# A change to a kernel

A Trainium2 kernel in Tile. Each change is traced through the code before it is run; then its result is given, and at the end why.

## The inputs

From the reference program:

~~~python
kernel_name = 'mk_conv_seq_d4_conv_nhwc64_106bd7'
~~~

The reference program's inputs, by name, type and shape:

~~~text
x: float32 [4, 64, 64, 64]
L0_conv_Wq: float32 [64, 64]
L0_conv_bq: float32 [64]
L0_conv_Wk: float32 [64, 64]
L0_conv_bk: float32 [64]
L0_conv_Wv: float32 [64, 64]
L0_conv_bv: float32 [64]
L0_conv_gamma: float32 [1]
L1_conv_ln1_g: float32 [64]
L1_conv_ln1_b: float32 [64]
L1_conv_pw1_w: float32 [64, 256]
L1_conv_pw1_b: float32 [256]
L1_conv_dw_w: float32 [3, 3, 1, 256]
L1_conv_dw_b: float32 [256]
L1_conv_sca_w: float32 [128, 128]
L1_conv_sca_b: float32 [128]
L1_conv_pw2_w: float32 [128, 64]
L1_conv_pw2_b: float32 [64]
L1_conv_beta: float32 [1, 1, 1, 64]
L1_conv_ln2_g: float32 [64]
L1_conv_ln2_b: float32 [64]
L1_conv_pw3_w: float32 [64, 256]
L1_conv_pw3_b: float32 [256]
L1_conv_pw4_w: float32 [128, 64]
L1_conv_pw4_b: float32 [64]
L1_conv_gamma: float32 [1, 1, 1, 64]
L3_conv_g_W: float32 [64, 32]
L3_conv_g_b: float32 [32]
L3_conv_phi_W: float32 [64, 32]
L3_conv_phi_b: float32 [32]
L3_conv_theta_W: float32 [64, 32]
L3_conv_theta_b: float32 [32]
L3_conv_w_W: float32 [32, 64]
L3_conv_w_b: float32 [64]
L3_conv_gamma: float32 [64]
L3_conv_beta: float32 [64]
~~~

## The kernel

This version passes the check below. Parts that the changes do not touch are left out, as marked.

~~~python
from contextlib import ExitStack
import concourse.bass as bass
import concourse.tile as tile
from concourse import mybir
from concourse.masks import make_identity
from concourse._compat import with_exitstack
F32 = mybir.dt.float32
AF = mybir.ActivationFunctionType
ALU = mybir.AluOpType
AX = mybir.AxisListType
PSUM = bass.MemoryType.PSUM
@with_exitstack
def general_path(ctx: ExitStack, tc: tile.TileContext, a: dict, out: bass.AP):
    nc = tc.nc
    B, H, W, C = a["x"].shape
    N = H * W
    assert (B, H, W, C) == (4, 64, 64, 64)
    EPS1, EPS3 = 1e-6, 1e-3
    const = ctx.enter_context(tc.tile_pool(name="const", bufs=1))
    keep = ctx.enter_context(tc.tile_pool(name="keep", bufs=1))
    big = ctx.enter_context(tc.tile_pool(name="big", bufs=3))
    xp = ctx.enter_context(tc.tile_pool(name="xp", bufs=3))
    wk = ctx.enter_context(tc.tile_pool(name="wk", bufs=8))
    vp = ctx.enter_context(tc.tile_pool(name="vp", bufs=1))
    sm = ctx.enter_context(tc.tile_pool(name="sm", bufs=3))
    pp = ctx.enter_context(tc.tile_pool(name="pp", bufs=2, space=PSUM))
    pa = ctx.enter_context(tc.tile_pool(name="pa", bufs=2, space=PSUM))
    def new_ps():
        return pp.tile([128, 1024], F32, tag="ps", name="ps")
    def new_acc():
        return pa.tile([128, 1024], F32, tag="acc", name="acc")
    def new_wk():
        return wk.tile([128, 1024], F32, tag="wk", name="wk")
    def new_big():
        return big.tile([128, 66 * 66], F32, tag="big", name="big")
    def new_x():
        return xp.tile([128, 32 * 65], F32, tag="x", name="x")[:, 0:2048]
    def new_xp():
        t = xp.tile([128, 32 * 65], F32, tag="x", name="x")
        return t.rearrange("p (w h) -> p w h", h=65)
    mm = nc.tensor.matmul
    act = nc.scalar.activation
    stt = nc.vector.scalar_tensor_tensor
    xr = keep.tile([128, 2, N], F32, name="xr")
    wy = keep.tile([128, 2, W, C], F32, name="wy")
# ... lines 46 to 50 left out
    ident = const.tile([128, 128], F32, name="ident")
    make_identity(nc, ident)
    jmat = const.tile([128, 128], F32, name="jmat")
# ... lines 54 to 56 left out
    cmat = const.tile([128, 128], F32, name="cmat")
    nc.vector.tensor_sub(cmat, ident, jmat)
    bnmat = const.tile([128, 128], F32, name="bnmat")
    nc.gpsimd.memset(bnmat, 1.0 / (B * N))
    ones = const.tile([128, 64], F32, name="ones")
    nc.gpsimd.memset(ones, 1.0)
    eps1 = const.tile([128, 1], F32, name="eps1")
    nc.gpsimd.memset(eps1, EPS1)
    eps3 = const.tile([128, 1], F32, name="eps3")
# ... lines 66 to 83 left out
    rows = const.tile([n_rows, 128], F32, name="rows")
# ... lines 85 to 97 left out
    vec = const.tile([128, n_rows], F32, name="vec")
    ps = new_ps()
# ... lines 100 to 104 left out
    def V(nm, i=0, lo=0, hi=128):
        k = col[nm] + i
        return vec[lo:hi, k : k + 1]
    gam0 = const.tile([128, 1], F32, name="gam0")
# ... lines 109 to 111 left out
    def bcast_rows(nm):
        n = a[nm].shape[0]
        t = const.tile([128, n], F32, name="bc_" + nm)
        nc.gpsimd.dma_start(
            out=t, in_=a[nm].rearrange("(o n) -> o n", o=1).to_broadcast([128, n])
        )
        return t
# ... lines 119 to 123 left out
    def load2(nm):
        n = a[nm].shape[1]
        t = const.tile([128, n], F32, name="w_" + nm)
        for d in range(2):
            nc.gpsimd.dma_start(out=t[64 * d : 64 * d + 64, :], in_=a[nm])
        return t
# ... lines 130 to 133 left out
    def doubled(nm):
        n = a[nm].shape[1]
        t = const.tile([128, 2, 64], F32, name="d_" + nm)
        if n < 64:
            nc.gpsimd.memset(t, 0.0)
        for d in range(2):
            for e in range(2):
                nc.gpsimd.dma_start(out=t[64 * d : 64 * d + 64, e, 0:n], in_=a[nm])
        return t.rearrange("p e n -> p (e n)")
# ... lines 143 to 146 left out
    sca = const.tile([128, 128], F32, name="sca")
    nc.gpsimd.dma_start(out=sca, in_=a["L1_conv_sca_w"])
    pw2 = const.tile([128, C], F32, name="pw2")
    nc.gpsimd.dma_start(out=pw2, in_=a["L1_conv_pw2_w"])
    pw4 = const.tile([128, C], F32, name="pw4")
    nc.gpsimd.dma_start(out=pw4, in_=a["L1_conv_pw4_w"])
    www = const.tile([128, 65], F32, name="www")
# ... lines 154 to 157 left out
    diag = const.tile([128, 9, 128], F32, name="diag")
    for k in range(9):
        nc.vector.tensor_scalar_mul(diag[:, k, :], ident, V("L1_conv_dw_w", 2 * k))
    pwb = const.tile([128, 2, 2], F32, name="pwb")
# ... lines 162 to 164 left out
        ps = new_ps()
# ... lines 166 to 168 left out
    resb = const.tile([128, 2], F32, name="resb")
# ... lines 170 to 172 left out
        xs = [new_x(), new_x()]
# ... lines 174 to 184 left out
    def tok(x, s, j):
        if len(x.shape) == 3:
            return x[64 * s : 64 * s + 64, bass.ts(j, 8), 0:64]
        return x[64 * s : 64 * s + 64, bass.ts(j, 512)]
    def layer0(x):
# ... lines 190 to 198 left out
        v = vp.tile([128, 32, C], F32, tag="v", name="v")
# ... lines 200 to 214 left out
        acc = [new_acc(), new_acc()]
        before = None
        for t in range(33):
            now = None
            if t < 32:
                e = [new_wk() for _ in range(4)]
                nmx = sm.tile([128, 4], F32, tag="nmx", name="nmx")
                sums = sm.tile([128, 4], F32, tag="sums", name="sums")
                vq = sm.tile([128, 4, C], F32, tag="vq", name="vq")
# ... lines 224 to 248 left out
            if now:
                nm = sm.tile([128, 1], F32, tag="nm", name="nm")
                nc.vector.tensor_reduce(nm, nmx, AX.X, ALU.min)
                wr = sm.tile([128, 4], F32, tag="wr", name="wr")
                act(wr, nmx, AF.Exp, bias=nm, scale=-1.0)
                tot = sm.tile([128, 1], F32, tag="tot", name="tot")
                prod = sm.tile([128, 4], F32, tag="prod", name="prod")
                stt(prod, sums, 1.0, wr, ALU.mult, ALU.mult, accum_out=tot)
                rec = sm.tile([128, 1], F32, tag="rec", name="rec")
# ... lines 258 to 268 left out
    def norm(x, g):
        y = new_xp()
        for j in range(4):
            ps = new_ps()
            xs = x[:, bass.ts(j, 512)]
            mm(ps[:, 0:512], cmat, xs, start=True, stop=True)
            t = new_wk()
            act(t[:, 0:512], ps[:, 0:512], AF.Square)
            mm(ps[:, 512:1024], jmat, t[:, 0:512], start=True, stop=True)
            act(t[:, 512:1024], ps[:, 512:1024], AF.Sqrt, bias=eps1)
            nc.vector.reciprocal(t[:, 0:512], t[:, 512:1024])
            stt(
                y[:, bass.ts(j, 8), 0:64],
                ps[:, 0:512].rearrange("p (w h) -> p w h", h=H),
                g,
                t[:, 0:512].rearrange("p (w h) -> p w h", h=H),
                ALU.mult,
                ALU.mult,
            )
        return y
    def layer1(x):
# ... lines 290 to 316 left out
        ysum = sm.tile([128, 4], F32, tag="ysum", name="ysum")
# ... lines 318 to 347 left out
        ytot = sm.tile([128, 1], F32, tag="ytot", name="ytot")
        nc.vector.tensor_reduce(ytot, ysum, AX.X, ALU.add)
        ps = new_ps()
        mm(ps[:, 0:1], sca, ytot, start=True, stop=True)
        ch = sm.tile([128, 1], F32, tag="ch", name="ch")
        nc.vector.tensor_scalar(ch, ps[:, 0:1], 1.0 / N, V("L1_conv_sca_b"), ALU.mult, ALU.add)
        pw2s = sm.tile([128, C], F32, tag="pw2s", name="pw2s")
# ... lines 355 to 397 left out
    def neg_max(nmr, lhs, rhs, chunks):
        mx = sm.tile([128, 8, 4], F32, tag="mx", name="mx")
# ... lines 400 to 405 left out
        nm = sm.tile([128, 8], F32, tag="nm8", name="nm8")
        nc.vector.tensor_reduce(nm, mx, AX.X, ALU.max, negate=True)
        ps = new_ps()
        nc.tensor.transpose(ps[0:8, 0:128], nm, ident)
        nc.vector.tensor_copy(nmr, ps[0:8, 0:128])
    def layer2(x, b):
# ... lines 412 to 421 left out
        def maxima(ib):
            nmr = sm.tile([8, 128], F32, tag="nmr", name="nmr")
            neg_max(
                nmr,
                lambda r, ic: ko[0:64, bass.ts(ic, 128)],
                lambda r, jc: ko[0:64, bass.ts(jc, 512)],
                range(8 * ib, 8 * ib + 8),
            )
            nc.sync.dma_start(
                out=qm[64:65, bass.ts(ib, 1024)].rearrange("o (t n) -> o t n", t=8), in_=nmr
            )
# ... lines 433 to 480 left out
    def layer3(b):
# ... lines 482 to 502 left out
        gx = vp.tile([128, 32, 33], F32, tag="gx", name="gx")
# ... lines 504 to 519 left out
        def maxima(nb):
            nmr = sm.tile([8, 128], F32, tag="nmr", name="nmr")
# ... lines 522 to 534 left out
        for nb in range(4):
# ... lines 536 to 570 left out
            for r in range(2):
# ... lines 572 to 576 left out
                rec = sm.tile([128, 8], F32, tag="rec8", name="rec8")[p0 : p0 + 64, :]
# ... lines 578 to 584 left out
    xs = None
# ... lines 586 to 592 left out
    def channel_mean(src):
        ps = new_ps()
        for bp in range(2):
            part = sm.tile([128, C], F32, tag="part", name="part")
            nc.vector.tensor_reduce(part, src(bp).rearrange("p w c -> p c w"), AX.X, ALU.add)
            mm(ps[:, 0:C], bnmat, part, start=bp == 0, stop=bp == 1)
        return ps[:, 0:C]
    mean = const.tile([128, C], F32, name="mean")
    nc.vector.tensor_copy(mean, channel_mean(lambda bp: wy[:, bp]))
    def squares(bp):
        nc.vector.tensor_sub(wy[:, bp], wy[:, bp], mean.unsqueeze(1).to_broadcast([128, W, C]))
        t = new_big()[:, 0:N].rearrange("p (w c) -> p w c", c=C)
        act(t, wy[:, bp], AF.Square)
        return t
    scale = const.tile([128, C], F32, name="scale")
    act(scale, channel_mean(squares), AF.Sqrt, bias=eps3)
    nc.vector.reciprocal(scale, scale)
    nc.vector.tensor_mul(scale, scale, gam3)
    for bp in range(2):
        dst = out[2 * bp : 2 * bp + 2].rearrange("b h w c -> (b h) (w c)")
        for g in range(4):
# ... lines 614 to 616 left out
            nc.gpsimd.tensor_add(xv, xv, bet3.unsqueeze(1).to_broadcast([128, 16, C]))
            nc.vector.tensor_mul(wvv, wvv, scale.unsqueeze(1).to_broadcast([128, 16, C]))
            nc.vector.tensor_add(xv, xv, wvv)
            nc.sync.dma_start(out=dst[:, cols], in_=xr[:, bp, cols])
SHIFT0, SHIFT2 = -38.0, -80.0
LO, HI = 1e-26, 1e26
@with_exitstack
def fast_path(ctx: ExitStack, tc: tile.TileContext, a: dict, out: bass.AP, bad):
    nc = tc.nc
    B, H, W, C = a["x"].shape
    N = H * W
    assert (B, H, W, C) == (4, 64, 64, 64)
    EPS1, EPS3 = 1e-6, 1e-3
    const = ctx.enter_context(tc.tile_pool(name="const", bufs=1))
    keep = ctx.enter_context(tc.tile_pool(name="keep", bufs=1))
    big = ctx.enter_context(tc.tile_pool(name="big", bufs=5))
    ep = ctx.enter_context(tc.tile_pool(name="ep", bufs=6))
    tp = ctx.enter_context(tc.tile_pool(name="tp", bufs=2))
    xn = ctx.enter_context(tc.tile_pool(name="xn", bufs=1))
    sm = ctx.enter_context(tc.tile_pool(name="sm", bufs=2))
    pp = ctx.enter_context(tc.tile_pool(name="pp", bufs=3, space=PSUM))
    pa = ctx.enter_context(tc.tile_pool(name="pa", bufs=2, space=PSUM))
    PW = 65
    def new_ps(name="ps"):
        return pp.tile([128, 1024], F32, tag="ps", name=name)
    def new_acc(name="acc"):
        return pa.tile([128, 512], F32, tag="acc", name=name)
    def new_e(name="e"):
        return ep.tile([128, 2048], F32, tag="e", name=name)
    def new_t(name="t"):
        return tp.tile([128, 1024], F32, tag="t", name=name)
    def new_big(name):
        return big.tile([128, 4096], F32, tag="big", name=name)
    def new_pad(name="pad"):
        return big.tile([128, 66 * PW + 2], F32, tag="pad", name=name, bufs=1)
    mm = nc.tensor.matmul
    act = nc.scalar.activation
    stt = nc.vector.scalar_tensor_tensor
    X = keep.tile([128, B, 2048], F32, name="X")
    by_rows = "h (p q w) c -> p h q (w c)"
    rows_x = []
    parts = ((0, 4), (4, 8), (8, 16)), ((0, 8), (8, 16))
    def fetch_x(b, queues):
        if b % 2 == 0:
            fetch_x.both = new_big("xr")
        t = fetch_x.both[:, bass.ts(b % 2, 2048)].rearrange("p (q n) -> p q n", n=128)
        src = a["x"][b].rearrange(by_rows, p=2, q=16)
        for lo, hi in parts[b > 0]:
            for p in range(2):
                queues[p].dma_start(out=t[64 * p : 64 * p + 64, lo:hi], in_=src[p, :, lo:hi])
        rows_x.append(t)
    qk = const.tile([64, 128], F32, name="qk")
    nc.scalar.dma_start(out=qk[:, 0:64], in_=a["L0_conv_Wq"])
    nc.sync.dma_start(out=qk[:, 64:128], in_=a["L0_conv_Wk"])
    bq = const.tile([64, 1], F32, name="bq")
    nc.gpsimd.dma_start(out=bq, in_=a["L0_conv_bq"].rearrange("(n o) -> n o", o=1))
    fetch_x(0, (nc.sync, nc.scalar))
    gam0 = const.tile([128, 1], F32, name="gam0")
# ... lines 675 to 677 left out
    ident = const.tile([128, 128], F32, name="ident")
    make_identity(nc, ident)
    def blocks(nm, weight, n_out, places, width):
        t = const.tile([128, width], F32, name=nm)
        nc.gpsimd.memset(t, 0.0)
        for s, o in places:
            nc.gpsimd.dma_start(out=t[64 * s : 64 * s + 64, o : o + n_out], in_=a[weight])
        return t
    wv = blocks("wv", "L0_conv_Wv", 64, [(0, 0), (1, 64)], 128)
    def bcast_rows(nm):
        n = a[nm].shape[0]
        t = const.tile([128, n], F32, name="bc_" + nm)
        nc.gpsimd.dma_start(
            out=t, in_=a[nm].rearrange("(o n) -> o n", o=1).to_broadcast([128, n])
        )
        return t
# ... lines 694 to 722 left out
    vec = const.tile([128, n_rows], F32, name="vec")
    for b in range(1, B):
        fetch_x(b, (nc.sync, nc.sync))
    def V(nm, i=0, lo=0, hi=128):
        k = col[nm] + i
        return vec[lo:hi, k : k + 1]
    gb = bcast_rows("L3_conv_g_b")
    pw1 = blocks("pw1", "L1_conv_pw1_w", 256, [(0, 0), (1, 0)], 256)
    sca = const.tile([128, 128], F32, name="sca")
    nc.gpsimd.dma_start(out=sca, in_=a["L1_conv_sca_w"])
    pw2 = const.tile([128, C], F32, name="pw2")
    nc.gpsimd.dma_start(out=pw2, in_=a["L1_conv_pw2_w"])
    pw3 = blocks("pw3", "L1_conv_pw3_w", 256, [(0, 0), (1, 0)], 256)
    pw4 = const.tile([128, C], F32, name="pw4")
# ... lines 737 to 740 left out
    wo = const.tile([128, C], F32, name="wo")
    for k in range(4):
        nc.gpsimd.dma_start(out=wo[32 * k : 32 * k + 32, :], in_=a["L3_conv_w_W"])
    wq = const.tile([128, 128], F32, name="wq")
    bqk = const.tile([128, 1], F32, name="bqk")
    cmat = const.tile([128, 128], F32, name="cmat")
    nc.gpsimd.memset(cmat, 0.0)
    jsel = const.tile([128, 32], F32, name="jsel")
# ... lines 749 to 752 left out
    eps1 = const.tile([128, 1], F32, name="eps1")
    nc.gpsimd.memset(eps1, EPS1)
    eps3 = const.tile([128, 1], F32, name="eps3")
    nc.gpsimd.memset(eps3, EPS3)
    ones = const.tile([128, 64], F32, name="ones")
    nc.gpsimd.memset(ones, 1.0)
    half = const.tile([128, 256], F32, name="half")
    pwb = const.tile([128, 2, 2], F32, name="pwb")
    resb = const.tile([128, 2], F32, name="resb")
    def fold_qk():
        ps = new_ps()
# ... lines 764 to 770 left out
        ps = new_ps()
# ... lines 772 to 774 left out
        acc = new_acc()
# ... lines 776 to 780 left out
        ps = new_ps()
# ... lines 782 to 784 left out
        ps = new_ps()
# ... lines 786 to 789 left out
        for i, (w_, _, sh, bi) in enumerate(folds):
# ... lines 791 to 795 left out
        for i, (_, _, _, bi) in enumerate(folds):
# ... lines 797 to 799 left out
        for w_, g, _, _ in folds:
            nc.vector.tensor_scalar_mul(w_, w_, V(g))
        yield 5.0
        ps = new_ps()
        for i, (w_, _, _, _) in enumerate(folds):
            mm(ps[:, 512 * i : 512 * i + 256], cmat, w_, start=True, stop=True)
        for i, (w_, _, _, _) in enumerate(folds):
# ... lines 807 to 817 left out
    sums0 = const.tile([128, B, 32], F32, name="sums0")
    sums2 = const.tile([128, B, 32], F32, name="sums2")
    inv3 = const.tile([128, 2 * B + 1], F32, name="inv3")
    bst = const.tile([128, B, 2, 2, 6], F32, name="bst")
    def load_x(b):
        for lo, hi in ((0, 8), (8, 16)) if b else parts[0]:
            ps, n = new_ps(), 128 * (hi - lo)
            for i in range(lo, hi):
                nc.tensor.transpose(ps[:, bass.ts(i - lo, 128)], rows_x[b][:, i, :], ident)
            (nc.vector.tensor_copy if lo == 8 else nc.scalar.copy)(
                X[:, b, 128 * lo : 128 * hi], ps[:, 0:n]
            )
            yield 3.0
    def tok(x, s, j):
        return x[64 * s : 64 * s + 64, bass.ts(j, 512)]
    items, due = [], {}
    def at(i, fn):
        due.setdefault(i, []).append(fn)
    class Lane:
        def __init__(self):
            self.now, self.next, self.gens = 0.0, 0.0, []
        def add(self, *gens):
            if not self.gens:
                self.next = self.now
            self.gens += gens
        def step(self):
            try:
                self.next = max(self.next, self.now - 8.0) + next(self.gens[0])
            except StopIteration:
                self.gens.pop(0)
        def tick(self, us):
            self.now += us
            while self.gens and self.next <= self.now:
                self.step()
        def drain(self):
            while self.gens:
                self.step()
    conv, misc = Lane(), Lane()
    class Image:
        pass
    im = [Image() for _ in range(B)]
    def project0(b):
        x, m = X[:, b], im[b]
        m.q, yv = new_big("q"), new_big("yv")
        m.y = yv[:, 0:2048]
        m.v = yv[:, 2048:4096].rearrange("p (t c) -> p t c", c=C)
        once = ((0, "once"), (0, "v"), (1, "once"), (1, "v"))
        for j, w in once if b else ((0, "q"), (0, "v"), (1, "q"), (2, "q"), (1, "v"), (3, "q")):
            ps = new_ps()
            if w == "once":
                for o in range(2):
                    for s in range(2):
                        mm(
                            ps[64 * o : 64 * o + 64, bass.ts(s, 512)], wq[64 * s : 64 * s + 64, 0:64],
                            tok(x, s, 2 * j + o), start=True, stop=True,
                        )
                qs = m.q.rearrange("p (s n) -> p s n", s=2)
                for o in range(2):
                    own, other = slice(64 * o, 64 * o + 64), slice(64 - 64 * o, 128 - 64 * o)
                    n = bass.ts(2 * j + o, 512)
                    act(
                        qs[own, :, n], ps[own, :].rearrange("p (s n) -> p s n", s=2),
                        AF.Identity, bias=bqk[own, :],
                    )
                    nc.sync.dma_start(out=qs[other, :, n], in_=qs[own, :, n])
            elif w == "q":
                for o in range(0, 128, 64):
                    for s in range(2):
                        mm(
                            ps[o : o + 64, bass.ts(s, 512)], wq[64 * s : 64 * s + 64, o : o + 64],
                            tok(x, s, j), start=True, stop=True,
                        )
                for s in range(2):
                    nc.vector.tensor_scalar_add(
                        m.q[:, 2048 * s + 512 * j : 2048 * s + 512 * j + 512], ps[:, bass.ts(s, 512)], bqk
                    )
            else:
                for i in range(8):
                    mm(ps[:, bass.ts(i, 128)], x[:, bass.ts(8 * j + i, 128)], wv, start=True, stop=True)
                for s in range(2):
                    nc.vector.tensor_add(
                        m.v[:, 16 * s + 8 * j : 16 * s + 8 * j + 8, :],
                        ps.rearrange("p (t s c) -> p t s c", s=2, c=C)[:, :, s, :],
                        bv.unsqueeze(1).to_broadcast([128, 8, C]),
                    )
            yield 3.4
    between = []
    def layer0(b):
        x, m, first = X[:, b], im[b], len(items)
        tiles = {}
        def scores(t):
            es = [new_e() for _ in range(2)]
            zs = sm.tile([128, 4], F32, tag="zs", name="zs", bufs=4)
            vq = sm.tile([128, C], F32, tag="vq", name="vq", bufs=4)
            for g in range(4):
                if g == 2 and between:
                    between.pop()()
                ps = new_ps()
                for c in range(2):
                    for r in range(2):
                        rows_ = slice(64 * r, 64 * r + 64)
                        mm(
                            ps[64 * c : 64 * c + 64, bass.ts(r, 512)],
                            m.q[rows_, 128 * t + 64 * c : 128 * t + 64 * c + 64],
                            x[rows_, bass.ts(g, 512)], start=True, stop=True,
                        )
                act(
                    es[g // 2][:, bass.ts(g % 2, 1024)], ps, AF.Exp, bias=SHIFT0,
                    accum_out=zs[:, g : g + 1],
                )
            tiles[t] = es, vq, zs
        def scale(t):
            es, vq, zs = tiles[t]
            tot = sums0[:, b, t : t + 1]
            nc.vector.tensor_reduce(tot, zs, AX.X, ALU.add)
            rec = sm.tile([128, 1], F32, tag="rec", name="rec")
            nc.vector.reciprocal(rec, tot)
            nc.vector.tensor_scalar_mul(vq, m.v[:, t, :], rec)
        def products(p, half):
            accs = [new_acc() for _ in range(2)]
            for t in (2 * p, 2 * p + 1):
                es, vq, _ = tiles[t]
                for g in range(2):
                    for r in range(2):
                        mm(
                            accs[g][64 * r : 64 * r + 64, :], vq,
                            es[half][:, 1024 * g + 512 * r : 1024 * g + 512 * r + 512],
                            start=t == 2 * p, stop=t == 2 * p + 1,
                        )
            for g in range(2):
                cols = bass.ts(2 * half + g, 512)
                stt(
                    (x if p == 15 else m.y)[:, cols], accs[g], gam0,
                    (m.y if p else x)[:, cols], ALU.mult, ALU.add,
                )
        for t in range(32):
            items.append((lambda t=t: scores(t), 3.6))
        for p in range(16):
            for half in range(2):
                at(first + 2 * p + 2 + half, lambda p=p, half=half: products(p, half))
        for t in range(32):
            at(first + t, lambda t=t: scale(t))
    def norm(x, y):
        sq = [new_t("sq"), new_t("sq")]
        for i in range(2):
            act(sq[i], x[:, bass.ts(i, 1024)], AF.Square)
        yield 4.0
        ps = new_ps()
        for i, src in enumerate(((x, x), (sq[0], sq[1]))):
            for j in range(4):
                c = 512 * j if i == 0 else 512 * (j % 2)
                mm(
                    ps[32 * j : 32 * j + 32, bass.ts(i, 512)], jsel, src[j // 2][:, c : c + 512],
                    start=True, stop=True,
                )
        t = new_t()
        act(t[:, 0:512], ps[:, 0:512], AF.Square)
        stt(t[:, 0:512], t[:, 0:512], -1.0, ps[:, 512:1024], ALU.mult, ALU.add)
        yield 5.0
        act(t[:, 0:512], t[:, 0:512], AF.Ln, bias=eps1)
        act(t[:, 512:1024], t[:, 0:512], AF.Exp, scale=-0.5)
        yield 4.0
        for j in range(4):
            for h in range(2):
                nc.sync.dma_start(
                    out=y[64 * h : 64 * h + 64, bass.ts(j, 512)],
                    in_=t[32 * j + 16 * h : 32 * j + 16 * h + 16, 512:1024]
                    .unsqueeze(1).to_broadcast([16, 4, 512]),
                )
        yield 14.0
        for jp in range(2):
            cols = bass.ts(jp, 1024)
            nc.vector.tensor_mul(y[:, cols], y[:, cols], x[:, cols])
            yield 1.8
    def layer1(b):
        x = X[:, b]
        def pointwise(ps, w, r, src, j):
            for o in range(0, 128, 64):
                for s in range(2):
                    mm(
                        ps[o : o + 64, bass.ts(s, 512)],
                        w[64 * s : 64 * s + 64, 128 * r + o : 128 * r + o + 64],
                        tok(src, s, j), start=True, stop=True,
                    )
        y = xn.tile([128, 2048], F32, tag="xn", name="xn")
        yield from norm(x, y)
        yg = new_big("yg")
        yw = yg.rearrange("c (s q p h) -> c p q s h", s=2, p=2, h=H)
        ysum = sm.tile([128, 8], F32, tag="ysum", name="ysum")
        for r in (1, 0):
            pad = new_pad()
            nc.gpsimd.memset(pad[:, 0:PW], 0.0)
            nc.gpsimd.memset(pad[:, 65 * PW : 66 * PW + 2], 0.0)
            nc.gpsimd.memset(
                pad[:, PW : 65 * PW].rearrange("p (w h) -> p w h", h=PW)[:, :, 0:1], 0.0
            )
            inner = pad[:, PW + 1 : 65 * PW + 1].rearrange("c (p q s h) -> c q p s h", p=2, s=2, h=PW)
            for j in range(4):
                ps = new_ps()
                pointwise(ps, pw1, r, y, j)
                for s in range(2):
                    act(
                        inner[:, bass.ts(j, 4), :, s, 0:H],
                        ps[:, bass.ts(s, 512)].rearrange("c (q p h) -> c q p h", p=2, h=H),
                        AF.Identity, bias=pwb[:, 0, r : r + 1],
                    )
                yield 3.5
            for j in range(4):
                w0 = 16 * j
                y1 = new_t("y1").rearrange("p (w h) -> p w h", h=H)
                for k in range(9):
                    o = (w0 + k % 3) * PW + k // 3
                    win = pad[:, o : o + 16 * PW].rearrange("p (w h) -> p w h", h=PW)[:, :, 0:H]
                    wt = V("L1_conv_dw_w", 2 * k + r)
                    if k == 0:
                        nc.vector.tensor_scalar(y1, win, wt, V("L1_conv_dw_b", r), ALU.mult, ALU.add)
                    elif k < 8 or not r:
                        stt(y1, win, wt, y1, ALU.mult, ALU.add)
                    else:
                        for s in range(2):
                            stt(
# ... lines 1039 to 1050 left out
        ytot = sm.tile([128, 1], F32, tag="ytot", name="ytot")
        nc.vector.tensor_reduce(ytot, ysum, AX.X, ALU.add)
        yield 5.0
        ps = new_ps()
        mm(ps[:, 0:1], sca, ytot, start=True, stop=True)
        ch = sm.tile([128, 1], F32, tag="ch", name="ch")
        nc.vector.tensor_scalar(ch, ps[:, 0:1], 1.0 / N, V("L1_conv_sca_b"), ALU.mult, ALU.add)
        pw2s = sm.tile([128, C], F32, tag="pw2s", name="pw2s", bufs=1)
# ... lines 1059 to 1072 left out
        z = xn.tile([128, 2048], F32, tag="xn", name="xn")
# ... lines 1074 to 1091 left out
    def features2(b):
        x = X[:, b]
        im[b].ko = ko = new_big("ko")
        kv = ko[:, 0:N].rearrange("p (a e n) -> p a e n", e=2, n=128)
        for g in range(2):
# ... lines 1097 to 1099 left out
            for e, copy in enumerate((nc.vector.tensor_copy, nc.scalar.copy)):
                own, other = slice(64 * e, 64 * e + 64), slice(64 - 64 * e, 128 - 64 * e)
                copy(kv[own, bass.ts(g, 8), e, :], ps[own, :].rearrange("p (a n) -> p a n", n=128))
                nc.sync.dma_start(out=kv[other, bass.ts(g, 8), e, :], in_=kv[own, bass.ts(g, 8), e, :])
            yield 7.0
    def layer2(b):
        x, m, first = X[:, b], im[b], len(items)
        xw = x.rearrange("p (w h) -> p w h", h=H)
        m.ph = None
        m.zs = sm.tile([128, 32, 4], F32, tag="zs2", name="zs2")
        es, acc = {}, {}
        quads = ((0, 0), (1, 0), (0, 1), (1, 1))
        def scores(n):
            ib = n // 8
            for jb in range(4 * (n % 8), 4 * (n % 8) + 4):
                ps = new_ps()
                for r, c in quads:
                    rows_ = slice(64 * r, 64 * r + 64)
                    mm(
                        ps[64 * c : 64 * c + 64, bass.ts(r, 512)],
                        m.ko[rows_, 128 * jb + 64 * c : 128 * jb + 64 * c + 64],
                        m.ko[rows_, bass.ts(2 * ib + r, 512)], start=True, stop=True,
                    )
                if jb % 2 == 0:
                    e = new_e()
                es[n, jb] = e[:, bass.ts(jb % 2, 1024)]
                act(es[n, jb], ps, AF.Exp, bias=SHIFT2, accum_out=m.zs[:, jb, ib : ib + 1])
        def products(n):
            ib = n // 8
            if n % 8 == 0:
                acc[0], acc[1] = new_acc(), new_acc()
            for jb in range(4 * (n % 8), 4 * (n % 8) + 4):
                for r, c in quads:
                    rows_ = slice(64 * r, 64 * r + 64)
                    mm(
                        acc[r][64 * c : 64 * c + 64, :], xw[rows_, jb, :],
                        es[n, jb][rows_, bass.ts(c, 512)], start=jb == 0, stop=jb == 31,
                    )
            if n % 8 == 7:
                if m.ph is None:
                    m.ph = new_big("ph")
                nc.scalar.copy(m.ph[:, 2048:2560], acc[0])
                nc.vector.tensor_add(m.ph[:, 2048:2560], m.ph[:, 2048:2560], acc[1])
        def turn(ib):
            ps = new_ps()
            for i in range(4):
                nc.tensor.transpose(
                    ps[:, bass.ts(i, 128)], m.ph[:, 2048 + 128 * i : 2176 + 128 * i], ident
                )
            nc.vector.tensor_copy(
                m.ph[:, bass.ts(ib, 512)].rearrange("p (r q h) -> p q r h", r=2, q=4),
                ps[:, 0:512].rearrange("p (q r h) -> p q r h", q=4, r=2),
            )
# ... lines 1153 to 1157 left out
    def close2(b):
        x, m = X[:, b], im[b]
        nc.vector.tensor_reduce(sums2[:, b, :], m.zs, AX.X, ALU.add)
        rz = sm.tile([128, 32], F32, tag="rz2", name="rz2")
        nc.vector.reciprocal(rz, sums2[:, b, :])
        for i in range(4):
            d = m.ph[:, bass.ts(i, 512)].rearrange("p (w h) -> p w h", h=H)
            nc.vector.tensor_mul(d, d, rz[:, bass.ts(i, 8)].unsqueeze(2).to_broadcast([128, 8, H]))
            xs = x[:, bass.ts(i, 512)]
            nc.vector.tensor_add(xs, xs, m.ph[:, bass.ts(i, 512)])
            yield 2.0 if i < 3 else 9.0
# ... lines 1169 to 1176 left out
        ps = new_ps()
# ... lines 1178 to 1187 left out
        ps, own = new_ps(), m.tg[:, 2048:3072].rearrange("p (s n) -> p s n", s=2)
# ... lines 1189 to 1203 left out
        ps = new_ps()
# ... lines 1205 to 1213 left out
    def layer3(b):
        m, first, last = im[b], len(items), b == B - 1
        es, st = {}, {}
        def scores(n):
            nb, mc = n // 32, n % 32
            e = es[n] = new_e()
            tiles = [new_ps(), new_ps()]
            for kp in range(2):
                for c in range(2):
                    for i in range(2):
                        rows_ = slice(64 * kp + 32 * i, 64 * kp + 32 * i + 32)
                        mm(
                            tiles[kp][64 * c : 64 * c + 64, bass.ts(i, 512)],
                            m.ph[rows_, 128 * mc + 64 * c : 128 * mc + 64 * c + 64],
                            m.th[rows_, bass.ts(nb, 512)], start=True, stop=True,
                        )
            act(e[:, 0:1024], tiles[0], AF.Exp)
            held.append(lambda: act(e[:, 1024:2048], tiles[1], AF.Exp))
            if not (mc == 1 and (nb or last)):
                held.pop()()
            for fn in small.get(first + n, []):
                fn()
        def products(n):
            nb, mc = n // 32, n % 32
            e, esum = es[n], m.tg[:, 2048:4096]
            if mc == 0:
                st["y"] = new_acc()
            if mc % 10 == 9 or (last and n >= 60):
                if mc == 9:
                    st["z"] = new_acc("accz")
                for k in range(4):
                    mm(
                        st["z"][32 * k : 32 * k + 32, :], ones[:, 0:32], e[:, bass.ts(k, 512)],
                        start=mc == 9, stop=False,
                    )
            elif mc == 1:
                nc.vector.tensor_add(esum, es[n - 1], e)
            elif mc:
                nc.vector.tensor_add(esum, esum, e)
            if last and n == 62:
                return
            if last and n == 63:
                sums()
            for i in (n - 1, n) if last and n == 63 else (n,):
                for k in range(4):
                    mm(
                        st["y"][32 * k : 32 * k + 32, :], m.gx[:, i % 32, :], es[i][:, bass.ts(k, 512)],
                        start=mc == 0, stop=i % 32 == 31,
                    )
            if mc == 31 and not (last and n == 63):
                st["yz"] = new_t("yz")
                nc.scalar.copy(st["yz"][:, 0:512], st["y"])
                if held:
                    held.pop()()
        def sums():
            for k in range(4):
                mm(
                    st["z"][32 * k : 32 * k + 32, :], ones[:, 0:32],
                    m.tg[:, 2048 + 512 * k : 2560 + 512 * k], start=False, stop=True,
                )
        def log(cols):
            st["inv"] = st.get("inv") or new_t("inv")
            act(st["inv"][:, cols], st["z"][:, cols], AF.Ln)
        def exp(cols):
            act(st["inv"][:, cols], st["inv"][:, cols], AF.Exp, scale=-1.0)
        def newton(nb):
            yz, z, t = st["yz"], st["z"], st.pop("inv")
            r, d = t[:, 0:512], t[:, 512:1024]
            nc.vector.tensor_mul(d, z, r)
            stt(d, d, -2.0, r, ALU.add, ALU.mult, accum_out=inv3[:, 2 * b + nb : 2 * b + nb + 1])
            stt(yz[:, 0:512], d, -1.0, yz[:, 0:512], ALU.mult, ALU.mult)
        def totals(n):
            sums()
            steps = [
                lambda: log(slice(0, 256)), lambda: log(slice(256, 512)),
                lambda: exp(slice(0, 256)), lambda: exp(slice(256, 512)), lambda: newton(n // 32),
            ]
            for i, fn in enumerate(steps):
                if n == 63 and b < 2:
                    fn()
                else:
                    small.setdefault(first + n + 5 + min(i, 3), []).append(fn)
        def project(yz, ps, c0, cols):
            for k in range(4):
                s, jj = k // 2, k % 2
                mm(
                    ps[64 * s : 64 * s + 64, 512 * jj : 512 * jj + c0], wo[32 * k : 32 * k + 32, :],
                    yz[32 * k : 32 * k + 32, cols], start=True, stop=True,
                )
        def close(nb):
            if b % 2 == 0 and nb == 0:
                wys["pair"] = new_big("wy") if b else new_pad("wy")
            if nb == 0:
                wys[b] = wys["pair"][:, bass.ts(b % 2, 2048)]
            ps = new_ps()
            project(st["yz"], ps, 512, slice(0, 512))
            wy = wys[b][:, bass.ts(nb, 1024)]
            act(wy, ps, AF.Identity, bias=V("L3_conv_w_b"))
            for i in range(2):
                nc.vector.bn_stats(bst[:, b, nb, i, :], wy[:, bass.ts(i, 512)])
# ... lines 1314 to 1356 left out
        more = [features2(b + 1)] if b + 1 < B else []
# ... lines 1358 to 1368 left out
    def run():
        nc.scalar.preload_act_table_set("natural_log_exp_and_others")
        fold, loads, first = fold_qk(), load_x(0), project0(0)
        next(fold)
        next(loads)
        next(fold)
        next(first)
        next(loads)
        between.append(lambda: next(loads))
        misc.add(first)
        conv_from[3] = setup()
        for i in range(max(max(due) + 1, len(items))):
            if i in misc_to:
                misc.drain()
            if i in misc_from:
                misc.add(*misc_from[i])
            if i in conv_from:
                conv.add(conv_from[i])
            us = 1.0
            if i < len(items):
                fn, us = items[i]
                fn()
            for lane in (conv, misc):
                lane.tick(us)
            for fn in due.get(i, []):
                fn()
            for lane in (conv, misc):
                lane.tick(us)
    def begin_out(i):
        b, g = i // 2, i % 2
        ps = new_ps("out")
        for k in range(8):
            mm(
                ps[:, bass.ts(k, 128)], X[:, b, 1024 * g + 128 * k : 1024 * g + 128 * k + 128], ident,
                start=k % 4 == 0, stop=False,
            )
        return ps
    def finish():
        early.append(begin_out(1))
        mv = sm.tile([128, 2], F32, tag="mv", name="mv")
        nc.vector.bn_aggr(mv, bst.rearrange("p b n i s -> p (b n i s)"))
        acc = new_acc()
        mm(acc[:, 0:2], half[:, 0:128], mv, start=True, stop=True)
        mm(acc[:, 2:3], half[:, 128:256], mv[:, 0:1], start=True, stop=True)
        early.append(begin_out(2))
        mean = sm.tile([128, 4], F32, tag="mean", name="mean")
        nc.vector.tensor_copy(mean[:, 0:3], acc[:, 0:3])
        stt(mean[:, 3:4], mean[:, 2:3], mean[:, 2:3], mean[:, 1:2], ALU.mult, ALU.add)
        rstd = sm.tile([128, 1], F32, tag="rstd", name="rstd")
        act(rstd, mean[:, 3:4], AF.Ln, bias=eps3)
        act(rstd, rstd, AF.Exp, scale=-0.5)
        mg = sm.tile([128, 1], F32, tag="mg", name="mg")
        stt(mg, mean[:, 0:1], -1.0, V("L3_conv_gamma"), ALU.mult, ALU.mult)
        scale = sm.tile([128, 1], F32, tag="scale", name="scale")
        nc.vector.tensor_mul(scale, rstd, V("L3_conv_gamma"))
        shift = sm.tile([128, 1], F32, tag="shift", name="shift")
# ... lines 1425 to 1429 left out
        def part(i):
            return X[:, i // 2, bass.ts(i % 2, 1024)], wys[i // 2][:, bass.ts(i % 2, 1024)]
        def end_out(i):
            for k in range(8):
                mm(
                    early[i][:, bass.ts(k, 128)], part(i)[1][:, bass.ts(k, 128)], dscale,
                    start=False, stop=k % 4 == 3,
                )
# ... lines 1438 to 1451 left out
        def add_shift(i):
            o = new_e("o")
            if i == 0:
                nc.vector.tensor_copy(shifts, acc2[:, 0:128])
            nc.vector.tensor_add(
                o[:, 0:1024].rearrange("p (k n) -> p k n", n=128),
                early[i].rearrange("p (k n) -> p k n", n=128),
                shifts.unsqueeze(1).to_broadcast([128, 8, 128]),
            )
            store(i, o)
        def by_p(x):
            return x.rearrange("c (q p h) -> c q p h", p=2, h=H)
        E, os, pss = len(early), {}, {}
        def add(i):
            os[i] = new_e("o")
            xs, ws = part(i)
            nc.vector.tensor_add(
                os[i][:, 1024:2048].rearrange("c (q h p) -> c q p h", p=2, h=H), by_p(xs), by_p(ws)
            )
        def turn_out(i):
            pss[i] = new_ps()
            for k in range(8):
                nc.tensor.transpose(
                    pss[i][:, bass.ts(k, 128)], os[i][:, 1024 + 128 * k : 1152 + 128 * k], ident
                )
# ... lines 1477 to 1500 left out
    def check_sums(mv):
# ... lines 1502 to 1507 left out
        good = sm.tile([128, 4], F32, tag="good", name="good")
        total = 0
        for i, (v, lo, hi) in enumerate(vals):
# ... lines 1511 to 1513 left out
            nc.vector.tensor_scalar(t[:, 0:n], v, lo, None, ALU.is_ge)
            stt(t[:, 0:n], v, hi, t[:, 0:n], ALU.is_le, ALU.mult, accum_out=good[:, i : i + 1])
        acc = new_acc()
        mm(acc[0:1, 0:4], ones[:, 0:1], good, start=True, stop=True)
        cnt = sm.tile([1, 1], F32, tag="cnt", name="cnt")
        nc.vector.tensor_reduce(cnt, acc[0:1, 0:4], AX.X, ALU.add)
        nc.vector.tensor_scalar(bad, cnt, -1.0, float(total), ALU.mult, ALU.add)
    with tc.manual_schedule(engines={mybir.EngineType.PE, mybir.EngineType.Activation, mybir.EngineType.DVE}):
        run()
        finish()
@with_exitstack
def conv_seq_kernel(ctx: ExitStack, tc: tile.TileContext, a: dict, out: bass.AP):
    nc = tc.nc
    flag = ctx.enter_context(tc.tile_pool(name="flag", bufs=1))
    bad = flag.tile([1, 1], mybir.dt.int32, name="bad")
    fast_path(tc, a, out, bad)
    n_bad = nc.values_load(bad[0:1, 0:1], min_val=0, max_val=1 << 20)
    with tc.If(n_bad > 0):
        general_path(tc, a, out)
_INS = [
# ... lines 1534 to 1540 left out
_OUTS = [((4, 64, 64, 64), "float32")]
def kernel(**inputs):
# ... lines 1543 to 1549 left out
    for name in _INS:
        v = _np.ascontiguousarray(inputs[name])
        arrays[f"in_{name}_dram"] = v
        args[name] = nc.dram_tensor(
            f"in_{name}_dram", v.shape, _mybir.dt.from_np(v.dtype), kind="ExternalInput"
        ).ap()
    outs = [
        nc.dram_tensor(f"out_{i}_dram", shape, _mybir.dt.from_np(_np.dtype(dtype)), kind="ExternalOutput").ap()
# ... lines 1558 to 1564 left out
~~~

## The check

Each version is built for the chip and then run in the instruction-level simulator with its race detector on. The run must end, and the outputs must be finite and agree with the reference within bounds. A version can fail by a data race, a semaphore race, a deadlock, NaN or inf, wrong values, a read of memory that it has not written, or a refusal by the build. The simulator fills memory that was never written with NaN and refuses most reads of bytes that still belong to an earlier tile. Tile gives a tile its slot at its first write; tiles of one tag take their slots in the order in which the code first writes them, while other ready work may be reordered; a deadlock over slots is found when the kernel is built.

## Change 1, to the kernel above

~~~diff
--- before.py
+++ after.py
@@ -634,13 +634,19 @@
     tp = ctx.enter_context(tc.tile_pool(name="tp", bufs=2))
     xn = ctx.enter_context(tc.tile_pool(name="xn", bufs=1))
     sm = ctx.enter_context(tc.tile_pool(name="sm", bufs=2))
-    pp = ctx.enter_context(tc.tile_pool(name="pp", bufs=3, space=PSUM))
-    pa = ctx.enter_context(tc.tile_pool(name="pa", bufs=2, space=PSUM))
+    pp = ctx.enter_context(tc.tile_pool(name="pp", bufs=1, space=PSUM))
     PW = 65
-    def new_ps(name="ps"):
-        return pp.tile([128, 1024], F32, tag="ps", name=name)
-    def new_acc(name="acc"):
-        return pa.tile([128, 512], F32, tag="acc", name=name)
+    PS = pp.tile([128, 4096], F32, name="PS")
+    turn_of = {"slots": [0, 1, 2, 3], "ps": 0, "acc": 0}
+    def new_ps():
+        s = turn_of["slots"][turn_of["ps"] % len(turn_of["slots"])]
+        turn_of["ps"] += 1
+        return PS[:, bass.ts(s, 1024)]
+    def take_slots(*slots):
+        turn_of["slots"], turn_of["ps"] = list(slots), 0
+    def new_acc():
+        turn_of["acc"] += 1
+        return PS[:, bass.ts(6 + turn_of["acc"] % 2, 512)]
     def new_e(name="e"):
         return ep.tile([128, 2048], F32, tag="e", name=name)
     def new_t(name="t"):
@@ -858,9 +864,8 @@
     im = [Image() for _ in range(B)]
     def project0(b):
         x, m = X[:, b], im[b]
-        m.q, yv = new_big("q"), new_big("yv")
-        m.y = yv[:, 0:2048]
-        m.v = yv[:, 2048:4096].rearrange("p (t c) -> p t c", c=C)
+        m.q = new_big("q")
+        m.v = new_big("v")[:, 0:2048].rearrange("p (t c) -> p t c", c=C)
         once = ((0, "once"), (0, "v"), (1, "once"), (1, "v"))
         for j, w in once if b else ((0, "q"), (0, "v"), (1, "q"), (2, "q"), (1, "v"), (3, "q")):
             ps = new_ps()
@@ -901,62 +906,73 @@
                         bv.unsqueeze(1).to_broadcast([128, 8, C]),
                     )
             yield 3.4
-    between = []
+    between, late, LAG = [], [], 6
+    def follow(lag=LAG):
+        if len(late) > lag:
+            late.pop(0)()
     def layer0(b):
-        x, m, first = X[:, b], im[b], len(items)
+        x, m = X[:, b], im[b]
         tiles = {}
-        def scores(t):
-            es = [new_e() for _ in range(2)]
-            zs = sm.tile([128, 4], F32, tag="zs", name="zs", bufs=4)
-            vq = sm.tile([128, C], F32, tag="vq", name="vq", bufs=4)
-            for g in range(4):
-                if g == 2 and between:
-                    between.pop()()
-                ps = new_ps()
-                for c in range(2):
-                    for r in range(2):
-                        rows_ = slice(64 * r, 64 * r + 64)
-                        mm(
-                            ps[64 * c : 64 * c + 64, bass.ts(r, 512)],
-                            m.q[rows_, 128 * t + 64 * c : 128 * t + 64 * c + 64],
-                            x[rows_, bass.ts(g, 512)], start=True, stop=True,
-                        )
-                act(
-                    es[g // 2][:, bass.ts(g % 2, 1024)], ps, AF.Exp, bias=SHIFT0,
-                    accum_out=zs[:, g : g + 1],
-                )
-            tiles[t] = es, vq, zs
+        def score(t, g):
+            es, _, zs = tiles[t]
+            ps = new_ps()
+            for c in range(2):
+                for r in range(2):
+                    rows_ = slice(64 * r, 64 * r + 64)
+                    mm(
+                        ps[64 * c : 64 * c + 64, bass.ts(r, 512)],
+                        m.q[rows_, 128 * t + 64 * c : 128 * t + 64 * c + 64],
+                        x[rows_, bass.ts(g, 512)], start=True, stop=True,
+                    )
+            act(
+                es[g // 2][:, bass.ts(g % 2, 1024)], ps, AF.Exp, bias=SHIFT0,
+                accum_out=zs[:, g : g + 1],
+            )
         def scale(t):
-            es, vq, zs = tiles[t]
+            _, vq, zs = tiles[t]
             tot = sums0[:, b, t : t + 1]
             nc.vector.tensor_reduce(tot, zs, AX.X, ALU.add)
             rec = sm.tile([128, 1], F32, tag="rec", name="rec")
             nc.vector.reciprocal(rec, tot)
             nc.vector.tensor_scalar_mul(vq, m.v[:, t, :], rec)
-        def products(p, half):
-            accs = [new_acc() for _ in range(2)]
-            for t in (2 * p, 2 * p + 1):
-                es, vq, _ = tiles[t]
-                for g in range(2):
-                    for r in range(2):
-                        mm(
-                            accs[g][64 * r : 64 * r + 64, :], vq,
-                            es[half][:, 1024 * g + 512 * r : 1024 * g + 512 * r + 512],
-                            start=t == 2 * p, stop=t == 2 * p + 1,
-                        )
-            for g in range(2):
-                cols = bass.ts(2 * half + g, 512)
-                stt(
-                    (x if p == 15 else m.y)[:, cols], accs[g], gam0,
-                    (m.y if p else x)[:, cols], ALU.mult, ALU.add,
-                )
+        def product(t, i):
+            if b == 0 and t == 0 and i == 0:
+                take_slots(0, 1)
+            es, vq, _ = tiles[t]
+            for s in range(2):
+                for r in range(2):
+                    j, rows_ = (i + 2 * r) % 4, slice(64 * r, 64 * r + 64)
+                    k = 1024 * (j % 2) + 512 * s
+                    mm(
+                        PS[64 * s : 64 * s + 64, 2048 + 512 * j : 2560 + 512 * j], vq[rows_, :],
+                        es[j // 2][rows_, k : k + 512],
+                        start=t == 0 and i < 2, stop=t == 31 and i >= 2,
+                    )
+            if t == 31 and i >= 2:
+                for j in (i, i - 2) if b == B - 1 else (i - 2, i):
+                    xs = x[:, bass.ts(j, 512)]
+                    stt(xs, PS[:, 2048 + 512 * j : 2560 + 512 * j], gam0, xs, ALU.mult, ALU.add)
+                if b == B - 1 and i == 3:
+                    take_slots(0, 1, 2)
+        def item(t):
+            tiles[t] = (
+                [new_e() for _ in range(2)], sm.tile([128, C], F32, tag="vq", name="vq", bufs=4),
+                sm.tile([128, 4], F32, tag="zs", name="zs", bufs=4),
+            )
+            for g in range(4):
+                if g == 2 and between:
+                    between.pop()()
+                score(t, g)
+                late.append(lambda g=g: product(t, g))
+                for lane in (conv, misc):
+                    lane.tick(1.8)
+                if g == 0 and t:
+                    scale(t - 1)
+                follow()
+            if t == 31:
+                scale(t)
         for t in range(32):
-            items.append((lambda t=t: scores(t), 3.6))
-        for p in range(16):
-            for half in range(2):
-                at(first + 2 * p + 2 + half, lambda p=p, half=half: products(p, half))
-        for t in range(32):
-            at(first + t, lambda t=t: scale(t))
+            items.append((lambda t=t: item(t), 0.0))
     def norm(x, y):
         sq = [new_t("sq"), new_t("sq")]
         for i in range(2):
@@ -1124,6 +1140,7 @@
                     e = new_e()
                 es[n, jb] = e[:, bass.ts(jb % 2, 1024)]
                 act(es[n, jb], ps, AF.Exp, bias=SHIFT2, accum_out=m.zs[:, jb, ib : ib + 1])
+                follow(0)
         def products(n):
             ib = n // 8
             if n % 8 == 0:
@@ -1240,7 +1257,7 @@
                 st["y"] = new_acc()
             if mc % 10 == 9 or (last and n >= 60):
                 if mc == 9:
-                    st["z"] = new_acc("accz")
+                    st["z"] = new_acc()
                 for k in range(4):
                     mm(
                         st["z"][32 * k : 32 * k + 32, :], ones[:, 0:32], e[:, bass.ts(k, 512)],
@@ -1396,7 +1413,7 @@
                 lane.tick(us)
     def begin_out(i):
         b, g = i // 2, i % 2
-        ps = new_ps("out")
+        ps = new_ps()
         for k in range(8):
             mm(
                 ps[:, bass.ts(k, 128)], X[:, b, 1024 * g + 128 * k : 1024 * g + 128 * k + 128], ident,
~~~

### Trace

1. The diff in order.
 - Pools: `pp` (3 slots of 2 banks) and `pa` (2 slots of 1 bank) become one tile `PS` of [128, 4096] fp32. `new_ps` and `new_acc` become rotating views.
 - `project0`: `m.y` goes and `m.v` has its own `big` tile.
 - `layer0`: scores are split by g. Products are queued in `late` and accumulate over all t in PS columns 2048 to 4095. The ends call `take_slots`.
 - `layer2.scores` calls `follow(0)`.
 - `new_acc("accz")` and `new_ps("out")` lose their names.

2. Space and banks. 4096 x 4 = 16384 bytes per partition, which is exactly the 8 banks. Slots 0, 1, 2, 3 are banks 0-1, 2-3, 4-5, 6-7. `6 + turn % 2` gives bank 7 first, then 6. Layer 0 product j uses bank 4+j. Each layer 0 product output is 512 columns in one bank, so none crosses a bank. `project0` still takes two `big` tiles per image, and the pool's bufs and tile size are unchanged, so its growth is zero.

3. Does the start-up rotation clobber something live? Until product(0,0), slots are 0..3, and slot 3 contains the accumulator banks. Printed `load_x` and `project0` finish reading `ps` before their yields, so reuse finds only finished data; accesses to one tile keep tracked RAW/WAR/WAW dependencies. The consumer of the `acc` inside the cut fold code is not printed, and whether cut `setup` takes an accumulator is not printed either.

4. Queue by hand. `late` is popped when its length exceeds 6, so product number k follows score number k+6. product(0,0) is issued after score(1,2). `scale(0)` was issued in item 1 at g=0, after all four `zs` columns of t=0. So `vq` is written first, and both `es` halves that i=0 needs (j=0 and j=2) are written. Middle trip: product(15,3) is number 63 and follows score 69, which is (17,1). At t=31, `scale(31)` runs at the end of the item, while product(31,0), number 124, follows score 130.

5. Slots of `e`. Item t+3 first writes the seventh tile at score 4t+12. The last reader of t's tiles, product(t,3), is issued after score 4t+9. Six buffers suffice, and PE meets no write that waits on a later PE instruction. `vq` and `zs` have 4 buffers and need at most 3. No slot cycle.

6. Accumulation. For i=0: r=0 gives j=0, r=1 gives j=2. For i=1: 1 and 3. For i=2: r=0 gives 2, r=1 gives 0. For i=3: 3 and 1. Bank 4 therefore gets token rows 0-63 at i=0 and rows 64-127 at i=2. Start holds only at t=0 with i<2, once for each bank and each 64-partition half s. The two halves are different quadrants, so one start does not clear the other; the Trainium skill's PSUM page puts the zero region at bank x written quadrants. The columns `1024*(j%2)+512*s` match the old half, g and r indexing. The total over 32 t is multiplied by `gam0` and added to x once, which equals the old repeated addition up to rounding.

7. Row tiles into one bank: could row tile 64 collide with row tile 0? Within one product the two r values go to different banks. Bank 4 by row tile 0 at i=0 is followed by a score (four matmuls on both row tiles), product i=1 (four), and another score before i=2. Matmuls complete in program order by the skill's tensor-engine page, and same-row-tile work sits between. An earlier bank-4 write is finished before the other tile reaches it. The same spacing separates i=2 from the next t's i=0.

8. End of an image. product(31,2) and (31,3) are numbers 126 and 127, issued after scores 132 and 133, in item 33 counted from `first`. Each runs its two `stt` after the second contribution to both banks. The next image's product(0,0) is behind them in the list, and its start waits on the `stt` read through tracking. Old code finished x in the due work of first+33, with a lane tick before it. A norm added at 34 or later sees the updated x in both versions. The printed `norm` reads both halves in its first step, so an earlier start would already have been wrong.

9. The last image. After item 127, six products remain. Layer 2's jb=0..5 pop them one each, done in its second item. Then `take_slots(0, 1, 2)` gives banks 0-5, with accumulators in 6-7. Would layer 2's first `new_acc` come before the pops? Its `at` lines are cut. products(0) placed after the second item's scores is safe; the placement cannot be proven here. For `e`, t=30 and 31 hold four and n=0 takes two; the next needs t=30's first tile, whose last reader popped at jb=1.

10. Two slots during the conv work. `norm` reads ps with Square and `stt` before yielding. `layer1.pointwise` ps is read by both `act` calls before yielding. `ch` reads at once. Scores consume each ps immediately. Nothing printed holds a view over two later `new_ps` calls in this phase.

11. Held views later. Layer 3 takes two slots and may defer the second Exp to the products of n-2; printed code takes no third ps between them, and three cyclic slots allow two more takes. An old free pool could skip a held slot, while this rotation cannot. That matters for `early`: `finish` takes begin_out(1), then begin_out(2), and entry 0 was taken earlier in cut lines. If a number of `new_ps` calls not divisible by 3 lies between entry 0 and entry 1, entry 1 or 2 lands on entry 0's slot, and its start would destroy the sum. The place of begin_out(0) relative to `close_last` is not shown, so this stays open.

12. Scheduler and names. `item` is 0.0 us, but four ticks of 1.8 give 7.2, equal to the old two ticks of 3.6. `max(due)` still has printed layer 3 use of `at`-like scheduling only in cut lines; `items` covers layer 0 regardless. `m.y` has no printed reader left. `late.append(lambda g=g: ...)` takes t from `item`'s own parameter, so binding is right.

13. Weighing. Printed lines give correct accumulation, x updates and slot lifetimes. The riskiest new access is the start of begin_out(2) in a blindly rotated slot while entry 0 is open; only cut lines decide it. Next is the long-lived bank 4-7 sum, closed by `take_slots(0, 1)` at its first write. No printed line fails, so the forecast is a pass, with wrong values as the main alternative.

Verdict before the run: it passes the check (chance of passing: 62 in 100).

### Result

The version failed with a data race.

~~~text
PsumBankConflict: PSUM bank conflict (core 0): PE WRITE(PS_83) and the earlier PE WRITE(PS_83) both use PSUM bank 7, partitions 0-31, and nothing orders them: the earlier instruction is PE instruction #90 and engine PE is only synchronized with PE instructions through #88. PSUM collision: two Tensor Engine matmuls from different row tiles (stationary operands at SBUF partitions 64 and 0, tiling mode 64x64) write the same PSUM bank quadrant (partitions 0-63 and 0-63) without ordering. The PE array runs different row tiles of one tiling mode concurrently; on trn2 this is NRT error 1004 (PSUM_COLLISION) at 4 or more fp32 columns per matmul and silently wrong sums at 1-2 columns.
Prior Instruction I-336 :  PE Matmult out=[dt.float32@PS_83_set+3584:[[4096, 64], [1, 512]]] in=[dt.float32@e_233_set+132096:[[2048, 64], [1, 512]], dt.float32@vq_234_set+4096:[[64, 64], [1, 64]]] start_tensor_calc=True stop_tensor_calc=False tile_size=(64, 64) tile_position=(64, 0) 
Current Instruction I-361 :  PE Matmult out=[dt.float32@PS_83_set+3584:[[4096, 64], [1, 512]]] in=[dt.float32@e_233_set+1024:[[2048, 64], [1, 512]], dt.float32@vq_234_set:[[64, 64], [1, 64]]] start_tensor_calc=False stop_tensor_calc=False tile_size=(64, 64) tile_position=(0, 0) 
  Fi
~~~

## Trying a fix

The message names two products of t=0 on bank 7, partitions 0-31. Instruction #90, with tile position (64, 0), is product(0,1), r=1, j=3. The current one, I-361 at position (0, 0), is product(0,3), r=0, j=3. Step 7 relied on completion order, but these two row tiles, which write one bank quadrant, need a wait or an explicit drain between them. PE is synchronized only through #88, before #90. In the plain rotation of slots 0 and 1, the second score after a product waits for the exp of a score issued before that product, so spacing alone orders nothing. The new mapping `j, rows_ = (i + 2 * r) % 4, slice(64 * r, 64 * r + 64)` alternates row tiles in every accumulator bank. A repair must keep one row tile per bank. Contracting all 128 partitions in each product does so, with the long sum and the lag kept; reordering i would still leave close pairs.

~~~diff
--- before.py
+++ after.py
@@ -941,12 +941,10 @@
             es, vq, _ = tiles[t]
             for s in range(2):
-                for r in range(2):
-                    j, rows_ = (i + 2 * r) % 4, slice(64 * r, 64 * r + 64)
-                    k = 1024 * (j % 2) + 512 * s
-                    mm(
-                        PS[64 * s : 64 * s + 64, 2048 + 512 * j : 2560 + 512 * j], vq[rows_, :],
-                        es[j // 2][rows_, k : k + 512],
-                        start=t == 0 and i < 2, stop=t == 31 and i >= 2,
-                    )
+                k = 1024 * (i % 2) + 512 * s
+                mm(
+                    PS[64 * s : 64 * s + 64, 2048 + 512 * i : 2560 + 512 * i], vq,
+                    es[i // 2][:, k : k + 512],
+                    start=t == 0, stop=t == 31,
+                )
             if t == 31 and i >= 2:
                 for j in (i, i - 2) if b == B - 1 else (i - 2, i):
~~~

Bank 4+i now receives only products with all 128 rows, two per t in separate partition halves, so no second row tile meets it. Each half starts once at t=0 and stops at t=31. Both banks read by the `stt` pair at i=2 or i=3 are complete by then, and `es` is needed no longer than before. The remaining risks lie in left-out lines: an accumulator taken by `setup` during layer 0, the first layer 2 accumulator, and the slot rotation around `early`. Chance of passing: 64 in 100.

The patched version stopped with an error in the simulator.

~~~text
RuntimeError: I-15974: start=True matmul into PS_83 clears the has_written bits of its PSUM bank on partitions 0-127 while an accumulation group is still open there (no stop=True yet): that group's next start=False matmul would overwrite its partial sums instead of accumulating
~~~

### A second try, on top of the first

The collision of row tiles no longer shows; a fault behind it does. I-15974 is a start=True matmul on partitions 0-127 of a PS bank whose group is still open. No source line is named. The likely writer is `begin_out`: it starts each bank at k % 4 == 0 with a 128-column output and stop=False, and only `end_out` stops it. Trace step 11 raised this case. Entry 0 of `early` stays open across whatever takes slots before `finish`. With one such take modulo 3, entries 0, 1 and 2 get slots a, c, a, so begin_out(2) restarts entry 0. The pool skipped an occupied slot; the new rotation `turn_of["slots"][turn_of["ps"] % ...]` does not. A repair must withhold each slot from `begin_out` until `add_shift` has read it.

~~~diff
--- before.py
+++ after.py
@@ -1413,4 +1413,8 @@
         b, g = i // 2, i % 2
         ps = new_ps()
+        order = turn_of["slots"]
+        at_ = (turn_of["ps"] - 1) % len(order)
+        turn_of.setdefault("out", {})[i] = order[at_]
+        take_slots(*order[at_ + 1 :], *order[:at_])
         for k in range(8):
             mm(
@@ -1474,4 +1478,5 @@
                 shifts.unsqueeze(1).to_broadcast([128, 8, 128]),
             )
+            turn_of["slots"].append(turn_of["out"][i])
             store(i, o)
         def by_p(x):
~~~

Each `begin_out` removes its slot from the rotation and the others follow oldest first, so entries 0, 1 and 2 hold distinct slots; `add_shift` returns them after its read is recorded. The new risk is a `new_ps` call while the list is empty, which divides by zero, should a left-out line call it between begin_out(2) and the first `add_shift`. An open group elsewhere, such as an accumulator in left-out lines, would also remain. Chance of passing: 66 in 100.

The patched version passed the check.

The run confirms that the two patches together pass; it was not run on a chip. The unpatched version stopped at the first fault; the run of the first patch reached the second. Full contraction cures the first by leaving no row tiles in the sums. The first try said that a repair must keep one row tile per bank. That is too strict: a semaphore wait at each change of row tile would also order the writes, and the conflict exists only within one bank and quadrant. It gives up the 64-row products, not the long sum or the lag. Reserving slots cures the overwriting. Until `add_shift` the slots are withheld from every `new_ps` call, not from `begin_out` alone as the second try put the need. That `begin_out` was the writer rested on left-out lines; the pass supports it but names no writer.

## Why change 1 failed

The rule that decides the first fault comes from the message and the PSUM skill page: two row tiles of one tiling mode must not write one bank quadrant without ordering, and queue order does not count. Before the change, `products` passed all of `vq` and of each `es` slice, so no row tiles existed there. The skill measured error 1004 when such writes overlap. Whether they overlap across the matmuls between them here was not run, so harm on a chip is unclear.

The second fault has its own rule: a matmul with start=True clears the written-bits of its whole bank on the quadrants that it writes. A bank with an open sum there must take no other start. Before the change, the pool kept a tile's slot until its last reader.

The trace in hindsight. Step 7 went wrong. It asked the right question and closed it with "Matmuls complete in program order by the skill's tensor-engine page, and same-row-tile work sits between". Completion order was taken as the ordering required between row tiles. The PSUM page the trace relied on elsewhere leaves that case to software, so distance in the queue is not a wait. Step 13 repeated the error when it said that no printed line fails: the printed `product` does.

Asking which wait covers the other tile's last write would have shown it. Nothing that PE waits for before `product(0, 3)` in the printed code covers a matmul of `product(0, 1)`.

Layer 2 held the contrast. It splits rows but writes `acc[r]`, one accumulator per row half.

Step 11 named a second risk, the slot of the first `early` entry, and left it open. The second message fits it, and the patched version, which takes those slots out of the rotation, passed.

To carry over. When a change splits a contraction into row tiles of one tiling mode that accumulate in one PSUM bank and quadrant, find for each change of row tile a semaphore wait of PE, or an explicit drain, that covers the other tile's last write; matmuls lying between them are neither. When a rotation replaces a pool, check also that it cannot hand out a slot whose sum is still open or whose values are still to be read.
